# A change to a kernel

A Trainium2 kernel in raw Bass for eight cores. Each change is traced through the code before it is run; then its result is given, and at the end why.

## The inputs

From the reference program:

~~~python
kernel_name = 'mk_sandwich_d1_jaxref_2048_9138f5'
~~~

The reference program's inputs, by name, type and shape, before any split over the cores:

~~~text
L0_attn_hidden_states: float32 [4, 2048, 2048]
L0_attn_wq_a: float32 [2048, 64]
L0_attn_q_a_norm_w: float32 [64]
L0_attn_wq_b: float32 [64, 2048]
L0_attn_wkv_a: float32 [2048, 128]
L0_attn_kv_a_norm_w: float32 [64]
L0_attn_wkv_b: float32 [64, 2048]
L0_attn_wo: float32 [1024, 2048]
L0_ffn_W: float32 [2048, 2048]
L0_ffn_b: float32 [2048]
L0_ffn_lora_A: float32 [8, 16, 2048]
L0_ffn_lora_B: float32 [8, 2048, 16]
L0_ffn_gate_w: float32 [8, 2048]
L0_ffn_gate_b: float32 [8]
~~~

## The kernel

This version passes the check below. Parts that the changes do not touch are left out, as marked.

~~~python
import contextlib
import math
import numpy as np
import concourse.bass as bass
import concourse.mybir as mybir
from concourse.bass_utils import run_bass_kernel_spmd
F32 = mybir.dt.float32
BF16 = mybir.dt.bfloat16
AF = mybir.ActivationFunctionType
ALU = mybir.AluOpType
AX = mybir.AxisListType
D = 2048
SEQ = 2048
NB = 4
NH = 16
# ... lines 16 to 21 stand in the diff
ACT_PRJ = [9 * (rt + 1) if rt < RT_O else 9 * RT_O + 5 * (rt - RT_O + 1) for rt in range(RT_F)]
def _yarn_cos_sin(seq_len=SEQ, dim=64):
    ROPE_BASE, FACTOR = 10000.0, 40.0
    BETA_FAST, BETA_SLOW = 32.0, 1.0
    ORIG_MAX, MSCALE = 4096, 0.707
    def mscale(scale, m=1.0):
        if scale <= 1:
            return 1.0
        return 0.1 * m * math.log(scale) + 1.0
    exponents = np.arange(0, dim, 2, dtype=np.float64) / dim
# ... lines 32 to 39 left out
    ramp = np.clip((np.arange(dim // 2, dtype=np.float64) - low) / (high - low), 0.0, 1.0)
    inv_freq = freq_inter * ramp + freq_extra * (1.0 - ramp)
    t = np.arange(seq_len, dtype=np.float64)
    freqs = np.outer(t, inv_freq)
    msc = mscale(FACTOR, MSCALE) / mscale(FACTOR, 0.0)
    emb = np.concatenate([freqs, freqs], axis=-1)
    cos = (np.cos(emb) * msc).astype(np.float32).T
    sin = (np.sin(emb) * msc).astype(np.float32).T
# ... lines 48 to 50 left out
_PERM = np.arange(64).reshape(32, 2).T.reshape(64).copy()
_PERM_ROT = _PERM[(np.arange(64) + 32) % 64].copy()
class Ev:
    def __init__(self, st, nc, name):
        self.sem = st.enter_context(nc.semaphore(name))
        self.n = 0
    def after(self, inst):
        inst.then_inc(self.sem, 1)
        self.n += 1
        return self.n
def build_full():
    nc = bass.Bass("TRN2", target_bir_lowering=False)
    def din(name, shape):
# ... lines 64 to 73 stand in the diff
    agw_d = din("agw", [D, 136])
    bcat_d = din("bcat", [128, D])
    brow_d = din("brow", [1, D])
    gateb_d = din("gateb", [128, 8])
    cosk_d = din("cosk", [64, SEQ])
# ... lines 79 to 85 stand in the diff
        E = ST.enter_context
        def sem(name):
            return E(nc.semaphore(name))
        def sb(st, name, shape, dt=BF16):
# ... lines 90 to 96 stand in the diff
        kvnw_b = sb(ST, "kvnw_b", [64, 1], F32)
        eps_b = sb(ST, "eps_b", [128, 1], F32)
        eps_r = sb(ST, "eps_r", [128, 1], F32)
        st6b = [sb(ST, f"st6b{i}", [128, 24], F32) for i in range(2)]
        mvb = [sb(ST, f"mvb{i}", [128, 2], F32) for i in range(2)]
        rstdb = [sb(ST, f"rstdb{i}", [128, 1], F32) for i in range(2)]
        Wt_sb = [sb(ST, f"Wt{t}", [128, D]) for t in range(8)]
        wo_b = sb(ST, "wo_b", [128, 8 * D])
        woL = [sb(ST, f"woL{p}", [128, NQ]) for p in range(8)]
        ST12 = contextlib.ExitStack()
        cT = sb(ST12, "cT", [128, SEQ])
        rqT = sb(ST12, "rqT", [64, NQ])
# ... lines 109 to 115 stand in the diff
        wkvbv_b = sb(ST1, "wkvbv_b", [64, NH * 64])
        xtmp = [sb(ST1, f"xtmp{i}", [128, D], F32) for i in range(3)]
        lnb = [sb(ST1, f"lnb{i}", [128, D]) for i in range(2)]
        slab = [sb(ST1, f"slab{i}", [128, D]) for i in range(2)]
        prj = [sb(ST1, f"prj{i}", [128, 192]) for i in range(2)]
        sqs = [sb(ST1, f"sqs{i}", [128, 64], F32) for i in range(2)]
# ... lines 122 to 125 left out
        kpF = sb(ST1, "kpF", [64, SEQ])
        krx = sb(ST1, "krx", [64, SEQ])
        psP = ST1.enter_context(nc.psum_tensor("psP", [128, 1024], F32))
        psC = ST1.enter_context(nc.psum_tensor("psC", [128, 512], F32))
        psQ = ST1.enter_context(nc.psum_tensor("psQ", [128, 512], F32))
        psV = [ST1.enter_context(nc.psum_tensor(f"psV{i}", [128, 1024], F32)) for i in range(2)]
# ... lines 132 to 148 stand in the diff
        lnT2 = [sb(ST, f"lnT2_{q}", [128, D]) for q in range(RT_O)]
        xaT = sb(ST, "xaT", [128, RT_O * 128])
        agw_b = sb(ST, "agw_b", [128, RT_F * 136])
        st6c = [sb(ST, f"st6c{i}", [128, 24], F32) for i in range(2)]
        mvc = [sb(ST, f"mvc{i}", [128, 2], F32) for i in range(2)]
        rstdc = [sb(ST, f"rstdc{i}", [128, 1], F32) for i in range(2)]
# ... lines 155 to 174 left out
        psW = [STw.enter_context(nc.psum_tensor(f"psW{i}", [128, 2048], F32)) for i in range(2)]
        STw.close()
        STt = contextlib.ExitStack()
        psT2 = [STt.enter_context(nc.psum_tensor(f"psT2{i}", [128, 1024], F32)) for i in range(2)]
        psA2 = [STt.enter_context(nc.psum_tensor(f"psA2_{i}", [128, 512], F32)) for i in range(2)]
        psXT = STt.enter_context(nc.psum_tensor("psXT", [128, 512], F32))
# ... lines 181 to 187 stand in the diff
        d_wt = [sem(f"d_wt{t}") for t in range(RT_F)]
        d_xre = [sem(f"d_xre{i}") for i in range(2)]
        d_xmid = [sem(f"d_xmid{i}") for i in range(2)]
        d_xr2 = [sem(f"d_xr2{i}") for i in range(2)]
        d_out = [sem(f"d_out{i}") for i in range(2)]
        p_eps, p_V1 = sem("p_eps"), sem("p_V1")
        v_wq, v_stat, v_nb, v_slab = sem("v_wq"), sem("v_stat"), sem("v_nb"), sem("v_slab")
# ... lines 195 to 204 stand in the diff
        v_e2, a_e2, v_xaw, t_XT, v_xaT = sem("v_e2"), sem("a_e2"), sem("v_xaw"), sem("t_XT"), sem("v_xaT")
        t_F, v_mvf, a_rf, v_out = sem("t_F"), sem("v_mvf"), sem("a_rf"), sem("v_out")
        vs = Ev(ST, nc, "v_self")
        as_ = Ev(ST, nc, "a_self")
        blk = E(nc.Block())
        @blk.sync
        def _sync(sp):
            for dst, src in ((qnw_b, qnw_d), (kvnw_b, kvnw_d), (gateb_b, gateb_d)):
                sp.dma_start(out=dst[:, :], in_=src[:, :]).then_inc(d_small, 16)
            for rt in range(RT_F):
                if rt >= 3:
# ... lines 216 to 222 stand in the diff
                    sp.wait_ge(a_ln2, q - 1)
                sp.dma_start(out=xre[q % 2][:, :],
                             in_=x_full[q * 128:(q + 1) * 128, :]).then_inc(d_xre[q % 2], 16)
            for q in range(RT_O):
                sp.wait_ge(d_xmid[q % 2], 16 * (q // 2 + 1))
                if q < 2:
                    sp.wait_ge(d_xmid[q % 2], 16 * (RT_O // 2))
                    sp.wait_ge(a_ln2, RT_O)
                else:
                    sp.wait_ge(d_out[q % 2], 16 * (q // 2))
                sp.dma_start(out=xre[q % 2][:, :],
                             in_=xmid_d[q * 128:(q + 1) * 128, :]).then_inc(d_xr2[q % 2], 16)
        @blk.gpsimd
# ... lines 236 to 249 stand in the diff
            for rt in range(RT_F):
                pl.memset(Vsb[rt][:, :], 1.0).then_inc(p_V1, 1)
            pl.wait_ge(v_rope, 1)
            pl.dma_start(out=wo_b[:, :].rearrange("p (t c) -> p t c", c=D),
                         in_=wo_d.rearrange("(t p) c -> p t c", p=128)).then_inc(d_wo, 16)
# ... lines 255 to 261 stand in the diff
            pl.dma_start(out=agw_b[:, :].rearrange("p (t c) -> p t c", c=136),
                         in_=agw_d.rearrange("(t p) c -> p t c", p=128)).then_inc(d_agw, 16)
            for q in range(RT_O):
                pl.wait_ge(v_res, q + 1)
                pl.dma_start(out=xmid_d[q * 128:(q + 1) * 128, :],
                             in_=xre[q % 2][:, :]).then_inc(d_xmid[q % 2], 16)
            pl.wait_ge(t_T2, 4 * RT_O)
            pl.dma_start(out=bcat_b[:, :], in_=bcat_d[:, :]).then_inc(d_bcat, 16)
            for q in range(RT_O):
                pl.wait_ge(v_out, q + 1)
                pl.dma_start(out=out_d[q * 128:(q + 1) * 128, :],
                             in_=xre[q % 2][:, :]).then_inc(d_out[q % 2], 16)
            pl.wait_ge(d_out[0], 16 * (RT_O // 2))
            pl.wait_ge(d_out[1], 16 * (RT_O // 2))
        @blk.tensor
        def _tensor(te):
            def transposes(rt):
                i2 = rt % 2
                te.wait_ge(a_ln, rt + 1)
                for bi in range(4):
                    half = bi % 2
                    if half == 0 and 2 * rt + bi // 2 >= 1:
                        te.wait_ge(a_slab, 2 * rt + bi // 2)
                    if half == 1 and 2 * rt + bi // 2 >= 1:
                        te.wait_ge(v_slab, 2 * rt + bi // 2)
                    for t in range(4):
                        tt = bi * 4 + t
                        mm = te.matmul(psP[:, half * 512 + t * 128:half * 512 + (t + 1) * 128],
                                       lnb[i2][:, tt * 128:(tt + 1) * 128], ident_b[:, :],
                                       start=True, stop=True)
                    mm.then_inc(t_T, 1)
            def project(rt):
# ... lines 294 to 296 left out
                for g in range(4):
# ... lines 298 to 301 left out
                    for t in range(g * 4, (g + 1) * 4):
                        mm = te.matmul(psC[:, 0:192], slab[i2][:, t * 128:(t + 1) * 128],
                                       wqkva_b[:, t * 192:(t + 1) * 192], start=(t == 0),
                                       stop=(t == RT_F - 1), skip_group_check=True)
                mm.then_inc(t_C, 1)
            def flip(rt):
# ... lines 308 to 311 left out
                mm = te.matmul(psQ[:, 0:128], prj[i2][:, 0:128], ident_b[:, :], start=True, stop=True)
                if rt < RT_O:
                    mm = te.matmul(psQ[0:64, 128:256], prj[i2][:, 128:192], ident_b[:, :],
                                   start=True, stop=True)
                mm.then_inc(t_P, 1)
            def values(rt):
                pv = psV[rt % 2]
                te.wait_ge(v_ct, rt + 1)
                if rt >= 2:
                    te.wait_ge(a_V, rt - 1)
                te.matmul(pv[:, 0:512], cT[0:64, rt * 128:(rt + 1) * 128], wkvbv_b[:, 0:512],
# ... lines 323 to 331 stand in the diff
                    project(rt - 1)
                if rt >= 2:
# ... lines 334 to 339 stand in the diff
            flip(RT_F - 2)
            values(RT_F - 3)
# ... lines 342 to 429 stand in the diff
                    te.wait_ge(v_res, q - 1)
                for p in range(8):
                    for c in range(4):
                        mm = te.matmul(psW[q % 2][:, c * 512:(c + 1) * 512],
                                       woL[p][:, q * 128:(q + 1) * 128],
                                       wo_b[:, p * D + c * 512:p * D + (c + 1) * 512],
                                       start=(p == 0), stop=(p == 7), skip_group_check=True)
                mm.then_inc(t_W, 1)
            def flip2(q, bi):
# ... lines 439 to 444 left out
                for t in range(4):
                    tt = bi * 4 + t
                    half = bi // 2
                    mm = te.matmul(psT2[bi % 2][:, half * 512 + t * 128:half * 512 + (t + 1) * 128],
                                   ln2b[q][:, tt * 128:(tt + 1) * 128], ident_b[:, :],
                                   start=True, stop=True)
                mm.then_inc(t_T2, 1)
            def gate(q):
                if q >= 2:
                    te.wait_ge(v_xaw, q - 1)
                for g in range(4):
# ... lines 456 to 459 left out
                    for t in range(g * 4, (g + 1) * 4):
                        mm = te.matmul(psA2[q % 2][:, 0:136], lnT2[q][:, t * 128:(t + 1) * 128],
                                       agw_b[:, t * 136:(t + 1) * 136], start=(t == 0),
                                       stop=(t == RT_F - 1), skip_group_check=True)
                mm.then_inc(t_A, 1)
            def flip_xa(q):
# ... lines 466 to 468 left out
                te.matmul(psXT[:, 0:128], xaw[q % 2][:, :], ident_b[:, :], start=True,
# ... lines 470 to 489 left out
            for q in range(RT_O):
                if q >= 2:
                    te.wait_ge(v_out, q - 1)
                for t in range(RT_F):
                    if q == 0:
                        te.wait_ge(d_wt[t], 16)
                    for c in range(4):
                        te.matmul(psF[q % 2][:, c * 512:(c + 1) * 512],
                                  lnT2[q][:, t * 128:(t + 1) * 128],
                                  Wt_sb[t][:, c * 512:(c + 1) * 512], start=(t == 0), stop=False,
                                  skip_group_check=True)
                if q == 0:
                    te.wait_ge(d_bcat, 16)
                for c in range(4):
                    te.matmul(psF[q % 2][:, c * 512:(c + 1) * 512], xaT[:, q * 128:(q + 1) * 128],
                              bcat_b[:, c * 512:(c + 1) * 512], start=False, stop=False,
                              skip_group_check=True)
                for c in range(4):
                    mm = te.matmul(psF[q % 2][:, c * 512:(c + 1) * 512], ones_b[0:1, :],
                                   brow_b[0:1, c * 512:(c + 1) * 512], start=False, stop=True,
                                   skip_group_check=True)
                mm.then_inc(t_F, 1)
        @blk.scalar
        def _scalar(ac):
            def ln_apply(rt):
# ... lines 515 to 519 left out
                ac.activation(rstd[i2][:, :], rstd[i2][:, :], AF.Exp,
                              scale=-0.5).then_inc(a_rstd, 1)
# ... lines 522 to 524 left out
                ac.activation(lnb[i2][:, :], xtmp[rt % 3][:, :], AF.Identity,
                              bias=nbias[i2][:, 0:1], scale=rstd[i2][:, 0:1]).then_inc(a_ln, 1)
            def slab_out(rt, bi):
# ... lines 528 to 531 left out
                ac.activation(slab[i2][:, bi * 512:(bi + 1) * 512],
                              psP[:, 0:512], AF.Identity).then_inc(a_slab, 1)
            def rms(dst, col, src, i2):
                n = as_.after(ac.activation(sqs[i2][:, :], src, AF.Square,
                                            accum_out=rstd[col][:, 0:1]))
                ac.wait_ge(as_.sem, n)
                n = as_.after(ac.activation(rstd[col][:, :], rstd[col][:, :], AF.Ln,
                                            scale=1.0 / 64.0, bias=eps_r[:, 0:1]))
                ac.wait_ge(as_.sem, n)
                n = as_.after(ac.activation(rstd[col][:, :], rstd[col][:, :], AF.Exp, scale=-0.5))
                ac.wait_ge(as_.sem, n)
                return as_.after(ac.activation(dst, src, AF.Identity, scale=rstd[col][:, 0:1]))
            def norms(rt):
# ... lines 545 to 549 left out
                n = as_.after(ac.activation(prj[i2][:, 64:128], psC[:, 64:128], AF.Identity))
# ... lines 551 to 553 left out
            def values_out(rt):
                ac.wait_ge(t_V, rt + 1)
                ac.activation(Vsb[rt][:, :].rearrange("p (h c) -> p h c", c=65)[:, :, 0:64],
                              psV[rt % 2][:, 0:1024].rearrange("p (h c) -> p h c", c=64),
                              AF.Identity).then_inc(a_V, 1)
# ... lines 559 to 566 left out
                    norms(rt - 1)
                if rt == 3:
                    ac.wait_ge(p_V1, RT_F)
                if rt >= 3:
                    values_out(rt - 3)
            norms(RT_F - 1)
# ... lines 573 to 591 stand in the diff
                n = as_.after(ac.activation(rstdb[qb][:, :], mvb[qb][:, 1:2], AF.Ln,
                                            bias=eps_b[:, 0:1]))
                ac.wait_ge(as_.sem, n)
                ac.activation(rstdb[qb][:, :], rstdb[qb][:, :], AF.Exp, scale=-0.5).then_inc(a_rb, 1)
                ac.wait_ge(v_mvc, q + 1)
                n = as_.after(ac.activation(rstdc[qb][:, :], mvc[qb][:, 1:2], AF.Ln,
                                            bias=eps_b[:, 0:1]))
                ac.wait_ge(as_.sem, n)
                ac.activation(rstdc[qb][:, :], rstdc[qb][:, :], AF.Exp, scale=-0.5).then_inc(a_rc, 1)
                ac.wait_ge(v_nbc, q + 1)
                ac.activation(ln2b[q][:, :], xre[qb][:, :], AF.Identity, bias=nbc[qb][:, 0:1],
                              scale=rstdc[qb][:, 0:1]).then_inc(a_ln2, 1)
            def flip2_out(q, bi):
                ac.wait_ge(t_T2, 4 * q + bi + 1)
                half = bi // 2
                ac.activation(lnT2[q][:, bi * 512:(bi + 1) * 512],
                              psT2[0][:, half * 512:(half + 1) * 512], AF.Identity).then_inc(a_ev, 1)
            def gate_exp(q):
                ac.wait_ge(v_e2, q + 1)
                ac.activation(e2s[:, :], e2s[:, :], AF.Exp).then_inc(a_e2, 1)
# ... lines 612 to 617 left out
            for q in range(RT_O):
                qb = q % 2
                ac.wait_ge(v_mvf, q + 1)
                n = as_.after(ac.activation(rstdb[qb][:, :], mvb[qb][:, 1:2], AF.Ln,
                                            bias=eps_b[:, 0:1]))
                ac.wait_ge(as_.sem, n)
                ac.activation(rstdb[qb][:, :], rstdb[qb][:, :], AF.Exp, scale=-0.5).then_inc(a_rf, 1)
        @blk.vector
# ... lines 626 to 632 stand in the diff
                ve.wait_ge(d_x[rt % 3], 16 * (rt // 3 + 1))
                for i in range(4):
                    n = vs.after(ve.bn_stats(st6[i2][:, i * 6:(i + 1) * 6],
                                             xtmp[rt % 3][:, i * 512:(i + 1) * 512]))
                ve.wait_ge(vs.sem, n)
                if rt >= 2:
                    ve.wait_ge(a_lnrs, rt - 1)
                ve.bn_aggr(mv[i2][:, :], st6[i2][:, :]).then_inc(v_stat, 1)
            def ln_bias(rt):
# ... lines 642 to 645 left out
                ve.scalar_tensor_tensor(nbias[i2][:, :], mv[i2][:, 0:1], -1.0, rstd[i2][:, :],
                                        ALU.mult, ALU.mult).then_inc(v_nb, 1)
# ... lines 648 to 654 left out
            def latents(rt):
                ve.wait_ge(t_P, rt + 1)
                cols = slice(rt * 128, (rt + 1) * 128)
                if rt < RT_O:
                    ve.tensor_copy(rqT[:, cols], psQ[0:64, 128:256])
                ve.tensor_copy(kpF[:, cols], psQ[64:128, 0:128])
                ve.tensor_scalar(cT[0:64, cols], psQ[0:64, 0:128], kvnw_b[:, 0:1], None,
                                 ALU.mult).then_inc(v_ct, 1)
            ln_stats(0)
            ln_bias(0)
# ... lines 665 to 670 stand in the diff
                    ln_bias(rt + 1)
                if rt >= 2:
                    latents(rt - 2)
            latents(RT_F - 2)
            latents(RT_F - 1)
            ve.wait_ge(v_ct, RT_F)
            ve.wait_ge(d_rope, 32)
            ve.tensor_copy(krx[0:32, :], kpF[32:64, :])
            n = vs.after(ve.tensor_copy(krx[32:64, :], kpF[0:32, :]))
            ve.wait_ge(vs.sem, n)
            ve.tensor_tensor(krx[:, :], krx[:, :], sink_b[:, :], ALU.mult)
            n = vs.after(ve.tensor_tensor(kpF[:, :], kpF[:, :], cosk_b[:, :], ALU.mult))
# ... lines 683 to 743 stand in the diff
                for i in range(4):
                    n = vs.after(ve.bn_stats(st6b[qb][:, i * 6:(i + 1) * 6],
                                             psW[qb][:, i * 512:(i + 1) * 512]))
                ve.wait_ge(vs.sem, n)
                ve.bn_aggr(mvb[qb][:, :], st6b[qb][:, :]).then_inc(v_mvb, 1)
                ve.wait_ge(v_mvb, q + 1)
                ve.wait_ge(a_rb, q + 1)
                n = vs.after(ve.tensor_scalar(psW[qb][:, :], psW[qb][:, :], mvb[qb][:, 0:1],
                                              rstdb[qb][:, 0:1], ALU.subtract, op1=ALU.mult))
                ve.wait_ge(vs.sem, n)
                ve.wait_ge(d_xre[qb], 16 * (q // 2 + 1))
                ve.tensor_tensor(xre[qb][:, :], xre[qb][:, :], psW[qb][:, :],
                                 ALU.add).then_inc(v_res, 1)
                ve.wait_ge(v_res, q + 1)
                for i in range(4):
                    n = vs.after(ve.bn_stats(st6c[qb][:, i * 6:(i + 1) * 6],
# ... lines 760 to 763 left out
                ve.scalar_tensor_tensor(nbc[qb][:, :], mvc[qb][:, 0:1], -1.0, rstdc[qb][:, :],
                                        ALU.mult, ALU.mult).then_inc(v_nbc, 1)
            def flip2_out(q, bi):
                ve.wait_ge(t_T2, 4 * q + bi + 1)
                half = bi // 2
                ve.tensor_copy(lnT2[q][:, bi * 512:(bi + 1) * 512],
                               psT2[1][:, half * 512:(half + 1) * 512]).then_inc(v_ev, 1)
            def gate_a(q):
                ve.wait_ge(t_A, q + 1)
                n = vs.after(ve.tensor_tensor(lg[:, :], psA2[q % 2][:, 128:136], gateb_b[:, :],
                                              ALU.add))
                ve.wait_ge(vs.sem, n)
            def gate_m1(q):
                n = vs.after(ve.reduce_max(m1[:, :], lg[:, :], axis=AX.X))
                ve.wait_ge(vs.sem, n)
            def gate_l2(q):
                n = vs.after(ve.tensor_scalar(msk1[:, :], lg[:, :], m1[:, 0:1], None, ALU.is_ge))
                ve.wait_ge(vs.sem, n)
                n = vs.after(ve.scalar_tensor_tensor(l2t[:, :], msk1[:, :], -1e9, lg[:, :], ALU.mult,
                                                     ALU.add))
                ve.wait_ge(vs.sem, n)
            def gate_w(q):
                n = vs.after(ve.reduce_max(m2[:, :], l2t[:, :], axis=AX.X))
# ... lines 787 to 790 left out
                n = vs.after(ve.tensor_scalar(g1[:, :], e2s[:, :], 1.0, None, ALU.add))
                ve.wait_ge(vs.sem, n)
                n = vs.after(ve.reciprocal(g1[:, :], g1[:, :]))
                ve.wait_ge(vs.sem, n)
                ve.tensor_tensor(g2[:, :], e2s[:, :], g1[:, :], ALU.mult)
                n = vs.after(ve.tensor_scalar(w8[:, :], msk1[:, :], g1[:, 0:1], None, ALU.mult))
                ve.wait_ge(vs.sem, n)
                n = vs.after(ve.scalar_tensor_tensor(w8[:, :], msk2[:, :], g2[:, 0:1], w8[:, :],
                                                     ALU.mult, ALU.add))
                ve.wait_ge(vs.sem, n)
                n = vs.after(ve.tensor_copy(w128[:, :].rearrange("p (a b) -> p a b", a=8),
                                            bass.AP(w8, 0, [[8, 128], [1, 8], [0, 16]])))
# ... lines 803 to 805 left out
                ve.tensor_tensor(xaw[q % 2][:, :], psA2[q % 2][:, 0:128], w128[:, :],
                                 ALU.mult).then_inc(v_xaw, 1)
# ... lines 808 to 829 left out
            for q in range(RT_O):
                qb = q % 2
                ve.wait_ge(t_F, q + 1)
                for i in range(4):
                    n = vs.after(ve.bn_stats(st6b[qb][:, i * 6:(i + 1) * 6],
# ... lines 835 to 839 left out
                n = vs.after(ve.tensor_scalar(psF[qb][:, :], psF[qb][:, :], mvb[qb][:, 0:1],
                                              rstdb[qb][:, 0:1], ALU.subtract, op1=ALU.mult))
                ve.wait_ge(vs.sem, n)
                ve.wait_ge(d_xr2[qb], 16 * (q // 2 + 1))
                ve.tensor_tensor(xre[qb][:, :], xre[qb][:, :], psF[qb][:, :],
                                 ALU.add).then_inc(v_out, 1)
    return nc
def make_in_maps(ins):
    hs = np.ascontiguousarray(np.asarray(ins["L0_attn_hidden_states"], dtype=np.float32))
    wq_a = np.asarray(ins["L0_attn_wq_a"], dtype=np.float32)
    qnw = np.asarray(ins["L0_attn_q_a_norm_w"], dtype=np.float32)
    wq_b = np.asarray(ins["L0_attn_wq_b"], dtype=np.float32)
    wkv_a = np.asarray(ins["L0_attn_wkv_a"], dtype=np.float32)
    kvnw = np.asarray(ins["L0_attn_kv_a_norm_w"], dtype=np.float32)
    wkv_b = np.asarray(ins["L0_attn_wkv_b"], dtype=np.float32)
    wo = np.asarray(ins["L0_attn_wo"], dtype=np.float32)
    W = np.asarray(ins["L0_ffn_W"], dtype=np.float32)
    bffn = np.asarray(ins["L0_ffn_b"], dtype=np.float32)
    lora_A = np.asarray(ins["L0_ffn_lora_A"], dtype=np.float32)
    lora_B = np.asarray(ins["L0_ffn_lora_B"], dtype=np.float32)
    gate_w = np.asarray(ins["L0_ffn_gate_w"], dtype=np.float32)
# ... lines 861 to 877 stand in the diff
    agw = np.concatenate([lora_A.transpose(2, 0, 1).reshape(D, 128), gate_w.T],
                         axis=1)
    bcat = np.ascontiguousarray(lora_B.transpose(0, 2, 1).reshape(128, D))
    wt = np.ascontiguousarray(W.T)
    shared = dict(
# ... lines 883 to 894 stand in the diff
        b, half = c // 2, c % 2
        order = np.arange(SEQ) if half == 0 else np.r_[NQ:SEQ, 0:NQ]
        m = dict(shared)
        m["x_full"] = np.ascontiguousarray(hs[b][order])
        m["cosk"] = np.ascontiguousarray(cosk[:, order])
# ... lines 900 to 902 left out
def kernel(**ins):
# ... lines 904 to 906 left out
    out = np.empty((NB, SEQ, D), np.float32)
    for c in range(8):
        b, half = c // 2, c % 2
        out[b, half * NQ:(half + 1) * NQ, :] = np.asarray(res.results[c]["out"])
    return out
~~~

## The check

Each version is built for the chip and then run in the instruction-level simulator with its race detector on. The run must end, and the outputs must be finite and agree with the reference within bounds. A version can fail by a data race, a semaphore race, a deadlock, NaN or inf, wrong values, a read of memory that it has not written, or a refusal by the build. The simulator fills memory that was never written with NaN and refuses most reads of bytes that still belong to an earlier tile.

## Change 1, to the kernel above

~~~diff
--- before.py
+++ after.py
@@ -16,6 +16,8 @@
 RT_F = 16
 RT_O = 8
 NQ = 1024
+NE = 6
+LAG = 3
 SCALE = 128.0 ** -0.5
 EPS_LN = 1e-5
 EPS_RMS = 1e-6
@@ -64,10 +66,11 @@
         return nc.dram_tensor(name, shape, F32, kind="ExternalInput").ap()
     x_full = din("x_full", [SEQ, D])
     wqkva_d = din("wqkva", [D, 192])
-    wqbaug_d = din("wqbaug", [64, NH * 192])
+    wqbaug_d = din("wqbaug", [64, NH * 128])
     qnw_d = din("qnw", [64, 1])
     kvnw_d = din("kvnw", [64, 1])
-    ktwt_d = din("ktwt", [128, NH * 128])
+    wqnt_d = din("wqnt", [64, NH * 64])
+    wknt_d = din("wknt", [64, NH * 64])
     wkvbv_d = din("wkvbv", [64, NH * 64])
     wo_d = din("wo", [NH * 64, D])
     wt_d = din("wt", [D, D])
@@ -79,7 +82,6 @@
     sink_d = din("sink", [64, SEQ])
     ident_d = din("ident", [128, 128])
     ones_d = din("ones1", [1, 128])
-    sel_d = din("sel8", [8, 512])
     out_d = nc.dram_tensor("out", [NQ, D], F32, kind="ExternalOutput").ap()
     xmid_d = nc.dram_tensor("xmid", [NQ, D], F32, kind="Internal").ap()
     with contextlib.ExitStack() as ST:
@@ -90,7 +92,7 @@
             return st.enter_context(nc.sbuf_tensor(name, shape, dt))
         ident_b = sb(ST, "ident_b", [128, 128])
         ones_b = sb(ST, "ones_b", [1, 128])
-        sel_b = sb(ST, "sel_b", [8, 512])
+        ones_f = sb(ST, "ones_f", [65, 1], F32)
         brow_b = sb(ST, "brow_b", [1, D])
         gateb_b = sb(ST, "gateb_b", [128, 8], F32)
         qnw_b = sb(ST, "qnw_b", [64, 1], F32)
@@ -109,7 +111,8 @@
         Vsb = [sb(ST12, f"V{rt}", [128, 1040]) for rt in range(RT_F)]
         cosk_b = sb(ST12, "cosk_b", [64, SEQ])
         sink_b = sb(ST12, "sink_b", [64, SEQ])
-        ktwt_b = sb(ST12, "ktwt_b", [128, NH * 128])
+        wqnt_b = sb(ST12, "wqnt_b", [64, NH * 64])
+        wknt_b = sb(ST12, "wknt_b", [64, NH * 64])
         wqbaug_b = sb(ST12, "wqbaug_b", [64, NH * 192])
         ST1 = contextlib.ExitStack()
         wqkva_b = sb(ST1, "wqkva_b", [128, RT_F * 192])
@@ -132,17 +135,14 @@
         ST1.close()
         ST2 = contextlib.ExitStack()
         QX = [sb(ST2, f"QX{i}", [128, NQ]) for i in range(2)]
-        QT = [sb(ST2, f"QT{i}", [128, NQ]) for i in range(2)]
-        eS = [sb(ST2, f"eS{i}", [128, NQ]) for i in range(5)]
-        den_r = sb(ST2, "den_r", [1, NQ])
+        eS = [sb(ST2, f"eS{i}", [128, NQ]) for i in range(NE)]
+        O_s = sb(ST2, "O_s", [65, NQ], F32)
         recT_b = sb(ST2, "recT_b", [128, 8])
-        rec8_b = sb(ST2, "rec8_b", [8, 128])
-        recB = sb(ST2, "recB", [64, NQ])
         u_s = sb(ST2, "u_s", [64, 512], F32)
         t_s = sb(ST2, "t_s", [64, 512], F32)
         psS = [ST2.enter_context(nc.psum_tensor(f"psS{i}", [128, 1024], F32)) for i in range(2)]
-        psO = ST2.enter_context(nc.psum_tensor("psO", [128, 1024], F32))
-        psPr = ST2.enter_context(nc.psum_tensor("psPr", [128, 1024], F32))
+        psO = [ST2.enter_context(nc.psum_tensor(f"psO{i}", [128, 512], F32)) for i in range(3)]
+        psPr = ST2.enter_context(nc.psum_tensor("psPr", [128, 512], F32))
         ST2.close()
         ST12.close()
         xre = [sb(ST, f"xre{i}", [128, D], F32) for i in range(2)]
@@ -181,7 +181,7 @@
         STt.close()
         psF = [ST.enter_context(nc.psum_tensor(f"psF{i}", [128, 2048], F32)) for i in range(2)]
         d_small, d_rope, d_wq = sem("d_small"), sem("d_rope"), sem("d_wq")
-        d_ktwt, d_wkvbv, d_ident = sem("d_ktwt"), sem("d_wkvbv"), sem("d_ident")
+        d_wqk, d_wkvbv, d_ident = sem("d_wqk"), sem("d_wkvbv"), sem("d_ident")
         d_rows, d_wqkva = sem("d_rows"), sem("d_wqkva")
         d_x = [sem(f"d_x{i}") for i in range(3)]
         d_wo, d_agw, d_bcat = sem("d_wo"), sem("d_agw"), sem("d_bcat")
@@ -195,10 +195,10 @@
         a_lnrs, a_rstd, a_ln, a_slab = sem("a_lnrs"), sem("a_rstd"), sem("a_ln"), sem("a_slab")
         t_T, t_C, t_P, t_V = sem("t_T"), sem("t_C"), sem("t_P"), sem("t_V")
         v_ct, a_V, v_rope = sem("v_ct"), sem("a_V"), sem("v_rope")
-        t_S, t_O, t_Q, t_QX = sem("t_S"), sem("t_O"), sem("t_Q"), sem("t_QX")
-        t_den, t_r8, t_BC = sem("t_den"), sem("t_r8"), sem("t_BC")
-        a_exp, a_den = sem("a_exp"), sem("a_den")
-        v_qt, v_qx, v_rec, v_rec8, v_wol = sem("v_qt"), sem("v_qx"), sem("v_rec"), sem("v_rec8"), sem("v_wol")
+        t_wqk, v_wqk, p_one = sem("t_wqk"), sem("v_wqk"), sem("p_one")
+        t_S, t_O, t_Qa, t_Qb = sem("t_S"), sem("t_O"), sem("t_Qa"), sem("t_Qb")
+        t_den, t_BC, a_exp = sem("t_den"), sem("t_BC"), sem("a_exp")
+        v_qa, v_qx, v_oev, v_rec, v_wol = sem("v_qa"), sem("v_qx"), sem("v_oev"), sem("v_rec"), sem("v_wol")
         t_W, v_mvb, a_rb, v_res, v_mvc, a_rc = sem("t_W"), sem("v_mvb"), sem("a_rb"), sem("v_res"), sem("v_mvc"), sem("a_rc")
         v_nbc, a_ln2 = sem("v_nbc"), sem("a_ln2")
         t_T2, a_ev, v_ev, t_A = sem("t_T2"), sem("a_ev"), sem("v_ev"), sem("t_A")
@@ -216,7 +216,7 @@
                     sp.wait_ge(a_ln, rt - 2)
                 sp.dma_start(out=xtmp[rt % 3][:, :],
                              in_=x_full[rt * 128:(rt + 1) * 128, :]).then_inc(d_x[rt % 3], 16)
-            sp.wait_ge(v_wol, NH)
+            sp.wait_ge(v_wol, 2 * NH)
             for q in range(RT_O):
                 if q >= 2:
                     sp.wait_ge(d_xmid[q % 2], 16 * (q // 2))
@@ -236,14 +236,16 @@
         def _pool(pl):
             pl.dma_start(out=cosk_b[:, :], in_=cosk_d[:, :]).then_inc(d_rope, 16)
             pl.dma_start(out=sink_b[:, :], in_=sink_d[:, :]).then_inc(d_rope, 16)
-            pl.dma_start(out=wqbaug_b[:, :], in_=wqbaug_d[:, :]).then_inc(d_wq, 16)
-            pl.dma_start(out=ktwt_b[:, :], in_=ktwt_d[:, :]).then_inc(d_ktwt, 16)
+            pl.dma_start(out=wqbaug_b[:, :].rearrange("p (h c) -> p h c", c=192)[:, :, 64:192],
+                         in_=wqbaug_d.rearrange("p (h c) -> p h c", c=128)).then_inc(d_wq, 16)
+            pl.dma_start(out=wqnt_b[:, :], in_=wqnt_d[:, :]).then_inc(d_wqk, 16)
+            pl.dma_start(out=wknt_b[:, :], in_=wknt_d[:, :]).then_inc(d_wqk, 16)
             pl.dma_start(out=wkvbv_b[:, :], in_=wkvbv_d[:, :]).then_inc(d_wkvbv, 16)
             pl.memset(eps_b[:, :], EPS_LN).then_inc(p_eps, 1)
             pl.memset(eps_r[:, :], EPS_RMS).then_inc(p_eps, 1)
+            pl.memset(ones_f[:, :], 1.0).then_inc(p_one, 1)
             pl.dma_start(out=ident_b[:, :], in_=ident_d[:, :]).then_inc(d_ident, 16)
             pl.dma_start(out=ones_b[:, :], in_=ones_d[:, :]).then_inc(d_rows, 16)
-            pl.dma_start(out=sel_b[:, :], in_=sel_d[:, :]).then_inc(d_rows, 16)
             pl.dma_start(out=brow_b[:, :], in_=brow_d[:, :]).then_inc(d_rows, 16)
             pl.dma_start(out=wqkva_b[:, :].rearrange("p (t c) -> p t c", c=192),
                          in_=wqkva_d.rearrange("(t p) c -> p t c", p=128)).then_inc(d_wqkva, 16)
@@ -255,7 +257,7 @@
             for t in range(8):
                 pl.dma_start(out=Wt_sb[t][:, :],
                              in_=wt_d[t * 128:(t + 1) * 128, :]).then_inc(d_wt[t], 16)
-            pl.wait_ge(v_wol, NH)
+            pl.wait_ge(v_wol, 2 * NH)
             for t in range(8, RT_F):
                 pl.dma_start(out=Wt_sb[t][:, :],
                              in_=wt_d[t * 128:(t + 1) * 128, :]).then_inc(d_wt[t], 16)
@@ -323,9 +325,17 @@
                           start=True, stop=True)
                 te.matmul(pv[:, 512:1024], cT[0:64, rt * 128:(rt + 1) * 128], wkvbv_b[:, 512:1024],
                           start=True, stop=True).then_inc(t_V, 1)
+            def merge_qk():
+                te.wait_ge(d_wqk, 32)
+                for h in range(NH):
+                    mm = te.matmul(psV[0][0:64, h * 64:(h + 1) * 64], wqnt_b[:, h * 64:(h + 1) * 64],
+                                   wknt_b[:, h * 64:(h + 1) * 64], start=True, stop=True)
+                mm.then_inc(t_wqk, 1)
             te.wait_ge(d_ident, 16)
             for rt in range(RT_F):
                 transposes(rt)
+                if rt == 0:
+                    merge_qk()
                 if rt == 1:
                     te.wait_ge(d_wqkva, 16)
                 if rt >= 1:
@@ -334,6 +344,7 @@
                     flip(rt - 2)
                 if rt == 3:
                     te.wait_ge(d_wkvbv, 16)
+                    te.wait_ge(v_wqk, 1)
                 if rt >= 3:
                     values(rt - 3)
             project(RT_F - 1)
@@ -342,88 +353,101 @@
             flip(RT_F - 1)
             values(RT_F - 2)
             values(RT_F - 1)
-            def head_q(h, c):
+            def query_a(h, c):
+                mm = te.matmul(psPr[:, :], wqbaug_b[:, h * 192:h * 192 + 128],
+                               rqT[:, c * 512:(c + 1) * 512], start=True, stop=True)
                 if c == 1:
-                    te.wait_ge(v_qt, 2 * h + 1)
-                elif h >= 2:
-                    te.wait_ge(v_wol, h - 1)
-                te.matmul(psPr[:, 0:512], wqbaug_b[:, h * 192:h * 192 + 128],
-                          rqT[:, c * 512:(c + 1) * 512], start=True, stop=True)
-                te.matmul(psPr[0:64, 512:1024], wqbaug_b[:, h * 192 + 128:h * 192 + 192],
-                          rqT[:, c * 512:(c + 1) * 512], start=True, stop=True).then_inc(t_Q, 1)
-            def head_qx(h):
-                te.wait_ge(v_qt, 2 * h + 2)
-                for c in range(2):
-                    te.matmul(psPr[:, c * 512:(c + 1) * 512], ktwt_b[:, h * 128:(h + 1) * 128],
-                              QT[h % 2][:, c * 512:(c + 1) * 512], start=True,
-                              stop=True).then_inc(t_QX, 1)
+                    mm._wait_ge(v_qx, 2 * h + 1)
+                elif h == 1:
+                    mm._wait_ge(v_qx, 2)
+                elif h >= 3:
+                    mm._wait_ge(v_wol, 2 * (h - 2))
+                elif h == 2:
+                    mm._wait_ge(v_qx, 4)
+                mm.then_inc(t_Qa, 1)
+            def query_b(h, c):
+                te.matmul(psPr[0:64, :], wqbaug_b[:, h * 192 + 128:h * 192 + 192],
+                          rqT[:, c * 512:(c + 1) * 512], start=True,
+                          stop=True).then_inc(t_Qb, 1)._wait_ge(v_qa, 2 * h + c + 1)
             def den_flip(h):
-                te.wait_ge(a_den, h + 1)
-                te.wait_ge(v_qx, 2 * min(h + 2, NH))
+                te.wait_ge(v_oev, 2 * h + 2)
+                if h + 2 < NH:
+                    te.wait_ge(v_qx, 2 * (h + 2) + 2)
+                else:
+                    te.wait_ge(v_wol, 2 * h)
                 for c in range(8):
-                    mm = te.matmul(psPr[:, c:c + 1], den_r[0:1, c * 128:(c + 1) * 128],
-                                   ones_b[0:1, 0:1], start=True, stop=True)
+                    mm = te.matmul(psPr[:, c:c + 1], O_s[64:65, c * 128:(c + 1) * 128],
+                                   ones_f[64:65, 0:1], start=True, stop=True)
                 mm.then_inc(t_den, 1)
-            def rec_flip(h):
-                te.wait_ge(v_rec, h + 1)
-                te.matmul(psPr[0:8, 128:256], recT_b[:, :], ident_b[:, :], start=True,
-                          stop=True).then_inc(t_r8, 1)
-            def rec_spread(h):
-                te.wait_ge(v_rec8, h + 1)
-                for c in range(8):
-                    mm = te.matmul(psPr[0:64, c * 128:(c + 1) * 128], sel_b[0:8, c * 64:(c + 1) * 64],
-                                   rec8_b[0:8, 0:128], start=True, stop=True)
+            def rec_spread(h, half):
+                if half == 0:
+                    te.wait_ge(v_rec, h + 1)
+                else:
+                    te.wait_ge(v_wol, 2 * h + 1)
+                for c in range(4):
+                    mm = te.matmul(psPr[0:64, c * 128:(c + 1) * 128],
+                                   bass.AP(recT_b, 4 * half + c, [[8, 128], [0, 64]]),
+                                   ident_b[:, :], start=True, stop=True)
                 mm.then_inc(t_BC, 1)
-            def scores(h, kt):
-                g = h * RT_F + kt
+            def scores(g):
+                h, kt = divmod(g, RT_F)
                 if kt == 0:
                     te.wait_ge(v_qx, 2 * h + 2)
-                mm = te.matmul(psS[g % 2][:, 0:512], cT[:, kt * 128:(kt + 1) * 128],
-                               QX[h % 2][:, 0:512], start=True, stop=True)
-                if g >= 2:
-                    mm._wait_ge(a_exp, g - 1)
-                te.matmul(psS[g % 2][:, 512:1024], cT[:, kt * 128:(kt + 1) * 128],
-                          QX[h % 2][:, 512:1024], start=True, stop=True).then_inc(t_S, 1)
-            def attend(h, kt):
-                if kt == 0 and h >= 1:
-                    te.wait_ge(v_wol, h)
-                te.matmul(psO[0:65, 0:512], Vsb[kt][:, h * 65:(h + 1) * 65], eS[kt % 5][:, 0:512],
-                          start=(kt == 0), stop=(kt == RT_F - 1),
-                          skip_group_check=True)._wait_ge(a_exp, h * RT_F + kt + 1)
-                te.matmul(psO[0:65, 512:1024], Vsb[kt][:, h * 65:(h + 1) * 65],
-                          eS[kt % 5][:, 512:1024], start=(kt == 0), stop=(kt == RT_F - 1),
-                          skip_group_check=True).then_inc(t_O, 1)
+                for c in range(2):
+                    mm = te.matmul(psS[g % 2][:, c * 512:(c + 1) * 512],
+                                   cT[:, kt * 128:(kt + 1) * 128],
+                                   QX[h % 2][:, c * 512:(c + 1) * 512], start=True, stop=True)
+                    if c == 0 and g >= 2:
+                        mm._wait_ge(a_exp, g - 1)
+                mm.then_inc(t_S, 1)
+            def attend(g):
+                h, kt = divmod(g, RT_F)
+                for c in range(2):
+                    i = 2 * h + c
+                    mm = te.matmul(psO[i % 3][0:65, :], Vsb[kt][:, h * 65:(h + 1) * 65],
+                                   eS[g % NE][:, c * 512:(c + 1) * 512], start=(kt == 0),
+                                   stop=(kt == RT_F - 1), skip_group_check=True)
+                    if kt == 0 and i >= 3:
+                        mm._wait_ge(v_oev, i - 2)
+                    if kt == RT_F - 1:
+                        mm.then_inc(t_O, 1)
             te.wait_ge(v_wq, 1)
-            te.wait_ge(d_ktwt, 16)
-            te.wait_ge(d_rows, 48)
+            te.wait_ge(p_one, 1)
+            te.wait_ge(d_rows, 32)
             te.wait_ge(v_rope, 1)
             te.wait_ge(a_V, RT_F)
-            head_q(0, 0)
-            head_q(0, 1)
-            head_qx(0)
-            for h in range(NH):
-                for kt in range(RT_F):
-                    scores(h, kt)
-                    if h > 0 and kt == 0:
+            query_a(0, 0)
+            query_b(0, 0)
+            query_a(0, 1)
+            query_b(0, 1)
+            for g in range(NH * RT_F):
+                h, kt = divmod(g, RT_F)
+                scores(g)
+                if g >= LAG:
+                    attend(g - LAG)
+                if h + 1 < NH:
+                    if kt == 0:
+                        query_a(h + 1, 0)
+                    if kt == 2:
+                        query_b(h + 1, 0)
+                    if kt == 5:
+                        query_a(h + 1, 1)
+                    if kt == 7:
+                        query_b(h + 1, 1)
+                if h > 0:
+                    if kt == 9:
                         den_flip(h - 1)
-                    if h > 0 and kt == 1:
-                        rec_flip(h - 1)
-                    if h > 0 and kt == 2:
-                        rec_spread(h - 1)
-                    if kt >= 4:
-                        attend(h, kt - 4)
-                    if h + 1 < NH and kt == 6:
-                        head_q(h + 1, 0)
-                    if h + 1 < NH and kt == 9:
-                        head_q(h + 1, 1)
-                    if h + 1 < NH and kt == 12:
-                        head_qx(h + 1)
-                for kt in range(RT_F - 4, RT_F):
-                    attend(h, kt)
+                    if kt == 10:
+                        rec_spread(h - 1, 0)
+                    if kt == 12:
+                        rec_spread(h - 1, 1)
+            te.wait_ge(a_exp, NH * RT_F)
+            for g in range(NH * RT_F - LAG, NH * RT_F):
+                attend(g)
             den_flip(NH - 1)
-            rec_flip(NH - 1)
-            rec_spread(NH - 1)
-            te.wait_ge(v_wol, NH)
+            rec_spread(NH - 1, 0)
+            rec_spread(NH - 1, 1)
+            te.wait_ge(v_wol, 2 * NH)
             te.wait_ge(d_wo, 16)
             for q in range(RT_O):
                 if q >= 2:
@@ -573,19 +597,9 @@
             values_out(RT_F - 3)
             values_out(RT_F - 2)
             values_out(RT_F - 1)
-            for h in range(NH):
-                for kt in range(RT_F):
-                    g = h * RT_F + kt
-                    if kt >= 5:
-                        ac.wait_ge(t_O, g - 4)
-                    elif h >= 1:
-                        ac.wait_ge(t_O, (h - 1) * RT_F + (15 if kt == 0 else 10 + kt) + 1)
-                    ac.activation(eS[kt % 5][:, :], psS[g % 2][:, 0:1024], AF.Exp,
-                                  scale=SCALE).then_inc(a_exp, 1)._wait_ge(t_S, g + 1)
-                ac.wait_ge(t_O, (h + 1) * RT_F)
-                if h >= 1:
-                    ac.wait_ge(t_den, h)
-                ac.activation(den_r[0:1, :], psO[64:65, 0:1024], AF.Identity).then_inc(a_den, 1)
+            for g in range(NH * RT_F):
+                ac.activation(eS[g % NE][:, :], psS[g % 2][:, :], AF.Exp,
+                              scale=SCALE).then_inc(a_exp, 1)._wait_ge(t_S, g + 1)
             for q in range(RT_O):
                 qb = q % 2
                 ac.wait_ge(v_mvb, q + 1)
@@ -626,7 +640,8 @@
         def _vector(ve):
             ve.wait_ge(d_wq, 16)
             ve.wait_ge(d_small, 48)
-            ve.tensor_scalar(wqbaug_b[:, :], wqbaug_b[:, :], qnw_b[:, 0:1], None,
+            wq3 = wqbaug_b[:, :].rearrange("p (h c) -> p h c", c=192)
+            ve.tensor_scalar(wq3[:, :, 64:192], wq3[:, :, 64:192], qnw_b[:, 0:1], None,
                              ALU.mult).then_inc(v_wq, 1)
             def ln_stats(rt):
                 i2 = rt % 2
@@ -665,6 +680,11 @@
             for rt in range(RT_F):
                 if rt + 1 < RT_F:
                     ln_stats(rt + 1)
+                if rt == 2:
+                    ve.wait_ge(t_wqk, 1)
+                    ve.tensor_scalar(wq3[:, :, 0:64],
+                                     psV[0][0:64, :].rearrange("p (h c) -> p h c", c=64),
+                                     qnw_b[:, 0:1], None, ALU.mult).then_inc(v_wqk, 1)
                 slab_out(rt, 1)
                 slab_out(rt, 3)
                 if rt + 1 < RT_F:
@@ -683,61 +703,60 @@
             ve.wait_ge(vs.sem, n)
             ve.wait_ge(t_V, RT_F)
             ve.tensor_tensor(cT[64:128, :], kpF[:, :], krx[:, :], ALU.add).then_inc(v_rope, 1)
-            def q_rope(h, c):
-                hb = h % 2
+            def query_a(h, c):
                 cols = slice(c * 512, (c + 1) * 512)
-                ve.wait_ge(t_Q, 2 * h + c + 1)
-                if h >= 2:
-                    ve.wait_ge(t_QX, 2 * (h - 1))
-                ve.tensor_copy(QT[hb][0:64, cols], psPr[0:64, 0:512])
-                ve.tensor_tensor(u_s[:, :], psPr[64:128, 0:512], cosk_b[:, cols], ALU.mult)
-                n = vs.after(ve.tensor_tensor(t_s[:, :], psPr[0:64, 512:1024], sink_b[:, cols],
-                                              ALU.mult))
-                ve.wait_ge(vs.sem, n)
-                ve.tensor_tensor(QT[hb][64:128, cols], u_s[:, :], t_s[:, :],
-                                 ALU.add).then_inc(v_qt, 1)
-            def qx_out(h):
-                if h >= 2:
+                ve.wait_ge(t_Qa, 2 * h + c + 1)
+                if h >= 2 and c == 0:
                     ve.wait_ge(t_S, (h - 1) * RT_F)
-                for c in range(2):
-                    cols = slice(c * 512, (c + 1) * 512)
-                    ve.wait_ge(t_QX, 2 * h + c + 1)
-                    ve.tensor_copy(QX[h % 2][:, cols], psPr[:, cols]).then_inc(v_qx, 1)
-            def rec_t(h):
+                ve.tensor_copy(QX[h % 2][0:64, cols], psPr[0:64, :])
+                ve.tensor_tensor(u_s[:, :], psPr[64:128, :], cosk_b[:, cols],
+                                 ALU.mult).then_inc(v_qa, 1)
+            def query_b(h, c):
+                cols = slice(c * 512, (c + 1) * 512)
+                ve.wait_ge(t_Qb, 2 * h + c + 1)
+                n = vs.after(ve.tensor_tensor(t_s[:, :], psPr[0:64, :], sink_b[:, cols], ALU.mult))
+                ve.wait_ge(vs.sem, n)
+                ve.tensor_tensor(QX[h % 2][64:128, cols], u_s[:, :], t_s[:, :],
+                                 ALU.add).then_inc(v_qx, 1)
+            def heads_evict(h, c):
+                i = 2 * h + c
+                ve.wait_ge(t_O, i + 1)
+                ve.tensor_copy(O_s[:, c * 512:(c + 1) * 512],
+                               psO[i % 3][0:65, :]).then_inc(v_oev, 1)
+            def inverse(h):
                 ve.wait_ge(t_den, h + 1)
-                if h >= 1:
-                    ve.wait_ge(t_r8, h)
                 with nc.allow_low_precision(reason="1/denom stored bf16 for the broadcast matmul"):
                     ve.reciprocal(recT_b[:, :], psPr[:, 0:8]).then_inc(v_rec, 1)
-            def rec_8(h):
-                ve.wait_ge(t_r8, h + 1)
-                if h >= 1:
-                    ve.wait_ge(t_BC, h)
-                ve.tensor_copy(rec8_b[:, :], psPr[0:8, 128:256]).then_inc(v_rec8, 1)
-            def heads_out(h):
+            def heads_out(h, c):
                 p, ph = h // 2, h % 2
-                ve.wait_ge(t_BC, h + 1)
-                n = vs.after(ve.tensor_copy(recB[:, :], psPr[0:64, 0:1024]))
-                ve.wait_ge(vs.sem, n)
-                ve.wait_ge(t_O, (h + 1) * RT_F)
-                ve.wait_ge(a_den, h + 1)
-                ve.tensor_tensor(woL[p][ph * 64:(ph + 1) * 64, :], psO[0:64, 0:1024], recB[:, :],
-                                 ALU.mult).then_inc(v_wol, 1)
-            q_rope(0, 0)
-            q_rope(0, 1)
-            qx_out(0)
+                cols = slice(c * 512, (c + 1) * 512)
+                ve.wait_ge(v_oev, 2 * h + 2)
+                ve.wait_ge(t_BC, 2 * h + c + 1)
+                ve.tensor_tensor(woL[p][ph * 64:(ph + 1) * 64, cols], O_s[0:64, cols],
+                                 psPr[0:64, :], ALU.mult).then_inc(v_wol, 1)
+            query_a(0, 0)
+            query_b(0, 0)
+            query_a(0, 1)
+            query_b(0, 1)
             for h in range(NH):
+                if h + 1 < NH:
+                    query_a(h + 1, 0)
                 if h > 0:
-                    rec_t(h - 1)
-                    rec_8(h - 1)
-                    heads_out(h - 1)
+                    heads_evict(h - 1, 0)
+                    heads_evict(h - 1, 1)
                 if h + 1 < NH:
-                    q_rope(h + 1, 0)
-                    q_rope(h + 1, 1)
-                    qx_out(h + 1)
-            rec_t(NH - 1)
-            rec_8(NH - 1)
-            heads_out(NH - 1)
+                    query_b(h + 1, 0)
+                    query_a(h + 1, 1)
+                    query_b(h + 1, 1)
+                if h > 0:
+                    inverse(h - 1)
+                    heads_out(h - 1, 0)
+                    heads_out(h - 1, 1)
+            heads_evict(NH - 1, 0)
+            heads_evict(NH - 1, 1)
+            inverse(NH - 1)
+            heads_out(NH - 1, 0)
+            heads_out(NH - 1, 1)
             for q in range(RT_O):
                 qb = q % 2
                 ve.wait_ge(t_W, q + 1)
@@ -861,17 +880,15 @@
     gate_b = np.asarray(ins["L0_ffn_gate_b"], dtype=np.float32)
     cosk, sink = _yarn_cos_sin()
     wqkva = np.concatenate([wkv_a[:, 0:64], wkv_a[:, 64 + _PERM], wq_a], axis=1)
-    wqbaug = np.empty((64, NH * 192), np.float32)
+    wqbaug = np.empty((64, NH * 128), np.float32)
+    wqnt = np.empty((64, NH * 64), np.float32)
+    wknt = np.empty((64, NH * 64), np.float32)
     for h in range(NH):
         base = h * 128
-        wqbaug[:, h * 192:h * 192 + 64] = wq_b[:, base:base + 64]
-        wqbaug[:, h * 192 + 64:h * 192 + 128] = wq_b[:, base + 64 + _PERM]
-        wqbaug[:, h * 192 + 128:h * 192 + 192] = wq_b[:, base + 64 + _PERM_ROT]
-    ktwt = np.zeros((128, NH * 128), np.float32)
-    eye64 = np.eye(64, dtype=np.float32)
-    for h in range(NH):
-        ktwt[0:64, h * 128:h * 128 + 64] = wkv_b[:, h * 128:h * 128 + 64].T
-        ktwt[64:128, h * 128 + 64:h * 128 + 128] = eye64
+        wqbaug[:, base:base + 64] = wq_b[:, base + 64 + _PERM]
+        wqbaug[:, base + 64:base + 128] = wq_b[:, base + 64 + _PERM_ROT]
+        wqnt[:, h * 64:(h + 1) * 64] = wq_b[:, base:base + 64].T
+        wknt[:, h * 64:(h + 1) * 64] = wkv_b[:, base:base + 64].T
     wkvbv = np.empty((64, NH * 64), np.float32)
     for h in range(NH):
         wkvbv[:, h * 64:(h + 1) * 64] = wkv_b[:, h * 128 + 64:h * 128 + 128]
@@ -883,12 +900,11 @@
         wqkva=wqkva, wqbaug=wqbaug,
         qnw=np.ascontiguousarray(qnw.reshape(64, 1)),
         kvnw=np.ascontiguousarray(kvnw.reshape(64, 1)),
-        ktwt=ktwt, wkvbv=wkvbv, wo=wo, wt=wt, agw=agw, bcat=bcat,
+        wqnt=wqnt, wknt=wknt, wkvbv=wkvbv, wo=wo, wt=wt, agw=agw, bcat=bcat,
         brow=bffn.reshape(1, D),
         gateb=np.broadcast_to(gate_b.reshape(1, 8), (128, 8)),
         ident=np.eye(128, dtype=np.float32),
-        ones1=np.ones((1, 128), np.float32),
-        sel8=np.repeat(np.eye(8, dtype=np.float32), 64, axis=1))
+        ones1=np.ones((1, 128), np.float32))
     shared = {k: np.ascontiguousarray(v, dtype=np.float32) for k, v in shared.items()}
     in_maps = []
     for c in range(8):
~~~

### Trace

1. The diff, in order.
   - Constants `NE = 6` and `LAG = 3`.
   - DRAM inputs: `wqbaug` shrinks to 128 columns per head, `wqnt`/`wknt` replace `ktwt`, and `sel8` goes.
   - SBUF: `ones_f` [65,1] F32, `wqnt_b`, `wknt_b`, `O_s` [65,1024] F32 and six `eS` arrive. `sel_b`, `ktwt_b`, `QT`, `den_r`, `rec8_b` and `recB` go.
   - PSUM: `psO` becomes three one-bank tensors and `psPr` one bank.
   - Semaphores: `d_wqk`, `t_wqk`, `v_wqk`, `p_one`, `t_Qa`, `t_Qb`, `v_qa` and `v_oev` are new. `v_wol` now counts 2 per head, and `t_O` counts 2 per head instead of 16.
   - Tensor: `merge_qk`, a new query path, and a flat loop over g. Scalar: exps only. Vector: scaling of the merge, eviction, inverse. Host: new weight arrays.

2. Space. ST12 exchanges 4096 bytes of `ktwt_b` for 2048 + 2048. ST loses 1024 bytes of `sel_b` and gains a few. ST2 gains 2048 (`eS`) and 4096 (`O_s`) and loses 4096 (`QT`), 2048, 2048 and the small ones. Nothing grows at the peak. PSUM in ST2: `psS` 4 banks, `psO` 3, `psPr` 1, in all exactly 8.

3. Merge arithmetic. `merge_qk` gives out[a,b] = sum over d of wq[a,d]·wk[b,d], since both host blocks are transposed to [d, rank]. Scaling rows by `qnw_b` and applying the result to `rqT` equals the former `ktwt` product. The identity half of `ktwt` passed rope rows through unchanged, and `QX[64:128]` now receives those directly. Values agree.

4. Who writes `wqbaug_b`? The DMA fills columns 64:192 of every 192, and it issues from gpsimd, where the fp32 to bf16 cast is legal. Vector scales them after `d_wq`. Columns 0:64 come from `psV[0]` at rt == 2, after `t_wqk`. Tensor passes `v_wqk` at rt == 3 and `v_wq` before the queries. All 192 columns are written before a read.

5. Is `psV[0]` reused too early? `values(0)` runs at rt == 3, after `te.wait_ge(v_wqk, 1)`. Can that stall? `merge_qk` needs only `d_wqk` at 32, from two unconditional Pool DMAs, and it follows `transposes(0)`. Vector has by then served the first rt 0 slab. It waits for `t_wqk` at rt 2, two trips after the merge was issued. No cycle. Each merge output is 64 fp32 columns inside one bank, with `start=True, stop=True`, so clearing the bank's bits harms no open sum.

6. Aliasing at the phase change. `psO[0..2]` and `psPr` lie over `psV`; `te.wait_ge(a_V, RT_F)` precedes the first write. `psS` lies over `psP`, `psC` and `psQ`, whose readers precede `v_rope` and `a_V` on their own engines. `ones_f` is covered by `p_one`. Rows 32 = `ones_b` + `brow_b`, consistent with the removed `sel_b` DMA.

7. `psPr` on the query path. `query_a(0,0)` is first. `query_b(0,0)` waits `v_qa` 1, raised by the op after the `QX` copy, so both reads are over. `query_a(0,1)` waits `v_qx` 1; `query_a(1,0)` waits 2; `query_a(2,0)`, issued at g=16 before any `den_flip`, waits 4. `query_a(3,0)` at g=32 follows `rec_spread(0,1)` at g=28 and waits `v_wol` 2, which is `heads_out(0,1)`. In general block h-2 spreads head h-3, whose second output is 2(h-2). Correct for every h.

8. `den_flip(h)` in block h+1 at kt 9 waits `v_qx` 2(h+2)+2, the last query read there, issued at kt 7. For h=14 it waits `v_wol` 28, head 13's output; for h=15, 30. `rec_spread` half 0 waits `v_rec`, half 1 waits the first `heads_out`. Each `psPr` writer therefore follows its last reader.

9. `den_flip` operands: `O_s[64:65, ...]` and `ones_f[64:65, 0:1]`, both fp32 and both at partition 64. The Trainium skill's TensorE page allows row positions 0/32/64/96 when the operands start there. The eight matmuls share one row tile, and their neighbours in this bank are semaphore-separated, so the row-tile collision has no pair. The spread computes sum over k of recT[k,c]·I[k,n] = recT[n,c], in columns c·128+n. That matches the flip's layout.

10. Does exp overwrite an `eS` still being read? exp(g) fills slot g%6, last read by attend(g-6). Tensor order is scores(g), then attend(g-3), so attend(g-4) precedes scores(g). The explicit `t_O` waits are gone. The TensorE page states that MATMULs start and complete in program order, so `t_S` at g+1 implies attend(g-6) finished. In the other direction, attend(g-3) needs `a_exp` g-2; scores(g) has already waited for g-1. g=3: needs 1, has 2. The tail waits `a_exp` 256. `psS[g%2]` is guarded by the same wait, which covers exp(g-2).

11. `psO` rotation. For i = 2h+c, bank i%3 was last used by i-3, and `v_oev` ≥ i-2 means that one is evicted. i=3 needs 1, i=31 needs 29. `t_O` rises at kt 15 for c=0 then c=1, so the wait i+1 matches.

12. Deadlock, block h=1. Tensor: g=16 scores, attend 13, `query_a(2,0)`; g=18 attend 15 raises `t_O` to 2; then `query_b(2,0)` waits `v_qa` 5. Vector: `query_a(2,0)` waits `t_S` 16, already issued, and raises `v_qa` to 5; then evictions of head 0, after which `query_b`. Attend 16 at g=19 needs `v_oev` 1 for i=3, supplied. kt 5 and 7 match vector's next items, then inverse at kt 9, outputs at 10 and 12. In block 15 there are no queries, and vector starts with evictions. At the end, attends 253 to 255 precede `den_flip(15)`, and vector waits in the same order. No cycle.

13. `QX` reuse: `query_a(h,0)` waits `t_S` (h-1)·16, so head h-2's scores are over. `u_s` is read only after the `vs.sem` wait of a later op. `recT_b` is rewritten after `heads_out` waited on both `t_BC` counts.

14. Is `O_s` rewritten while read? den_flip reads end before `inverse` passes `t_den`. `heads_out` reads: for h up to 14, the following `query_a` depends through `t_Qa` on `v_wol`. In loop 15 there is no query: `heads_evict(14,1)` follows `heads_out(13,1)` on Vector with no semaphore between. This is write after read on one engine; the VectorE page says the next op does not start until the pipe empties and warns only of read after write. A later write cannot overtake that earlier read. Head 15's eviction after head 14's output is alike. A detector stricter than the engine is a small residual risk.

15. Phase exit. SP, Pool and Tensor all wait `v_wol` 32. The last output depends on the last spread, which follows every attend, so `cT`, `Vsb` and `eS` are free.

16. Weighing. No fault is found. The riskiest new access is the exp write into `eS[g % NE]` without a `t_O` wait, closed by `scores(g)` standing after `attend(g-4)` in Tensor order together with `_wait_ge(t_S, g + 1)`. The residual risk is a race report on `O_s` in the last heads. The forecast is a pass.

Verdict before the run: it passes the check (chance of passing: 85 in 100).

### Result

The version failed with a data race.

~~~text
RaceCondition: Single-core race (core 0)
WRITE(O_s) without proper synchronization with prior op READ(O_s) which is DVE instruction #373, but this WRITE is only synchronized with DVE instructions through #372.
Prior Instruction I-5307 : DVE TensorTensor out=[dt.bfloat16@woL6_set+66048:[[1024, 64], [1, 512]]] in=[dt.float32@O_s_set+512:[[1024, 64], [1, 512]], dt.float32@psPr_set:[[512, 64], [1, 512]]] op=AluOpType.mult  update:S[v_wol]++1
Current Instruction I-5311 : DVE TensorCopy out=[dt.float32@O_s_set+512:[[1024, 65], [1, 512]]] in=[dt.float32@psO2_set:[[512, 65], [1, 512]]]  update:S[v_oev]++1
~~~

## Trying a fix

Step 14 located this pair: `heads_out(13, 1)`, DVE #373, reads `O_s+512` and raises `v_wol` to 28; `heads_evict(14, 1)` overwrites it, synchronized only through #372. A repair must order each eviction after the previous head's second output. One `v_wol` wait of 2h inside `heads_evict` also covers head 15.

~~~diff
--- before.py
+++ after.py
@@ -722,4 +722,6 @@
                 i = 2 * h + c
                 ve.wait_ge(t_O, i + 1)
+                if h >= 1:
+                    ve.wait_ge(v_wol, 2 * h)
                 ve.tensor_copy(O_s[:, c * 512:(c + 1) * 512],
                                psO[i % 3][0:65, :]).then_inc(v_oev, 1)
~~~

Before `heads_evict(h, c)` Vector has already issued both outputs of every earlier head, so `v_wol` reaches 2h without a later instruction and no cycle arises. The next increment follows the wait on the same engine. Heads 14 and 15 are thereby ordered; earlier heads were already ordered through the query chain. Space is unchanged. The remaining risk is a fault in the output phase that this race hid, which seems small because the `v_wol` count of 32 guards its entry. Chance of passing: 88 in 100.

The patched version passed the check.

The run confirms that a `v_wol` wait inside `heads_evict` closes the reported race and that the output phase hides no second fault; the patched version was not run on a chip. It orders the pair with a real completion wait. For the reported pair the wait only satisfies the detector, because by the held model described below a chip already orders it. For c = 0 it asks one count more than needed: that half was last read by `heads_out(h-1, 0)`, at 2h - 1.

## Why change 1 failed

The rule, from the message, is that the detector does not take DVE queue order as ordering a write after a read. Before the change `te.wait_ge(v_wol, h)` guarded `psO`, which `heads_out` read directly. Afterwards `t_Qa` covers evictions only while a next query exists.

On a chip the VectorE page's held model orders the pair: `heads_evict(14, 0)` writes from quadrant 0 after an output starting in quadrant 2, so it waits. Only the checker objects.

The trace in hindsight. Step 14 reached the exact pair, then closed it on "the next op does not start until the pipe empties" and filed the detector as residual risk. Two things were left unchecked. The same VectorE page says a next op that is not held starts earlier, so the quoted sentence alone gives no order; the held rule had to be applied. And the check includes a race detector, while this kernel waits on `vs.sem` and even on its own `v_res` between Vector instructions, which hints that queue order is not accepted, though most of those waits guard a read after a write.

Its range, "for h up to 14", holds only if h counts loops: the query covering `heads_evict(h, c)` is `query_a(h+2, 0)`, which exists only to head 13.

By the same count `heads_evict(15, 1)` against `heads_out(14, 1)` lacks an edge: its `t_O` 32 follows only `v_wol` 29 (not run without the wait). Step 14 called this pair alike, but the held model does not cover it: head 14's outputs and head 15's evictions all start in quadrant 0, in what they read and in what they write. The patched version orders it by waiting for 30.

To carry over. When a single buffer is rewritten each trip by the engine that last read it, find the semaphore edge from that read to the rewrite under this detector, and recheck it in the last trips where guarded work such as the next head's query drops out.
